# A change to a kernel

A Trainium2 kernel in raw Bass. Each change is traced through the code before it is run; then its result is given, and at the end why.

## The inputs

From the reference program:

~~~python
kernel_name = 'mk_xattn_seq_d4_seqx_r8_c7be42'
~~~

The reference program's inputs, by name, type and shape:

~~~text
x: float32 [32, 128, 128]
ctx_1024: float32 [32, 128, 128]
itok_BxS2_4_31999: int32 [32, 128]
ctxb_2048x64: float32 [32, 128, 64]
mask_BxS2_bf1: bool [32, 128]
mask_BxS_ik0: int32 [32, 128]
L0_xattn_sa_wq: float32 [128, 1024]
L0_xattn_sa_bq: float32 [1024]
L0_xattn_sa_wk: float32 [128, 1024]
L0_xattn_sa_bk: float32 [1024]
L0_xattn_sa_wv: float32 [128, 1024]
L0_xattn_sa_bv: float32 [1024]
L0_xattn_sa_wo: float32 [1024, 128]
L0_xattn_sa_bo: float32 [128]
L0_xattn_ca_wq: float32 [128, 1024]
L0_xattn_ca_bq: float32 [1024]
L0_xattn_ca_wk: float32 [128, 1024]
L0_xattn_ca_bk: float32 [1024]
L0_xattn_ca_wv: float32 [128, 1024]
L0_xattn_ca_bv: float32 [1024]
L0_xattn_ca_wo: float32 [1024, 128]
L0_xattn_ca_bo: float32 [128]
L0_xattn_ffn_w1: float32 [128, 512]
L0_xattn_ffn_b1: float32 [512]
L0_xattn_ffn_w2: float32 [512, 128]
L0_xattn_ffn_b2: float32 [128]
L0_xattn_ln1_g: float32 [128]
L0_xattn_ln1_b: float32 [128]
L0_xattn_ln2_g: float32 [128]
L0_xattn_ln2_b: float32 [128]
L0_xattn_ln3_g: float32 [128]
L0_xattn_ln3_b: float32 [128]
L1_xattn_Wq: float32 [128, 128]
L1_xattn_bq: float32 [128]
L1_xattn_Wk: float32 [128, 128]
L1_xattn_bk: float32 [128]
L1_xattn_Wv: float32 [128, 128]
L1_xattn_bv: float32 [128]
L2_xattn_e_wq: float32 [128, 128]
L2_xattn_e_wk: float32 [128, 128]
L2_xattn_e_wv: float32 [128, 128]
L2_xattn_e_wm: float32 [128, 128]
L2_xattn_e_w1: float32 [128, 256]
L2_xattn_e_w2: float32 [256, 128]
L2_xattn_e_g1: float32 [128]
L2_xattn_e_b1: float32 [128]
L2_xattn_e_g2: float32 [128]
L2_xattn_e_b2: float32 [128]
L2_xattn_d_wq0: float32 [128, 128]
L2_xattn_d_wk0: float32 [128, 128]
L2_xattn_d_wv0: float32 [128, 128]
L2_xattn_d_wm0: float32 [128, 128]
L2_xattn_d_wq1: float32 [128, 128]
L2_xattn_d_wk1: float32 [128, 128]
L2_xattn_d_wv1: float32 [128, 128]
L2_xattn_d_wm1: float32 [128, 128]
L2_xattn_d_w1: float32 [128, 256]
L2_xattn_d_w2: float32 [256, 128]
L2_xattn_d_g0: float32 [128]
L2_xattn_d_b0: float32 [128]
L2_xattn_d_g1: float32 [128]
L2_xattn_d_b1: float32 [128]
L2_xattn_d_g2: float32 [128]
L2_xattn_d_b2: float32 [128]
L3_xattn_A: float32 [64, 64]
L3_xattn_Bmat: float32 [128, 64]
L3_xattn_Cmat: float32 [64, 128]
L3_xattn_W_in: float32 [128, 128]
L3_xattn_b_in: float32 [128]
L3_xattn_W_qkv: float32 [384, 128]
L3_xattn_b_qkv: float32 [384]
L3_xattn_W_o: float32 [128, 128]
L3_xattn_b_o: float32 [128]
L3_xattn_W_prog: float32 [128, 64]
L3_xattn_b_prog: float32 [128]
L3_xattn_g1: float32 [128]
L3_xattn_beta1: float32 [128]
L3_xattn_g2: float32 [128]
L3_xattn_beta2: float32 [128]
~~~

## The kernel

This version passes the check below. Parts that the changes do not touch are left out, as marked.

~~~python
from contextlib import ExitStack
import numpy as np
import concourse.bass as bass
from concourse import mybir
F32 = mybir.dt.float32
BF16 = mybir.dt.bfloat16
I32 = mybir.dt.int32
U8 = mybir.dt.uint8
ALU = mybir.AluOpType
ACT = mybir.ActivationFunctionType
AX = mybir.AxisListType
B, T, E = 32, 128, 128
G = 4
GROUPS = B // G
GT = G * T
H0, D0 = 16, 64
C0 = H0 * D0 // 128
H1, D1 = 16, 8
H2, D2 = 8, 16
H3, D3 = 8, 16
FC0 = 4
FC2 = 2
NS = 64
NP = 64
BIG = 2.0 ** 100
SMALL = {"l1": (H1 // 4, D1 + 1), "l3": (H3 // 4, D3 + 1)}
SMALL_UNITS = G * (H1 + H3) // 4
UNITS = C0 * G // 2
def main_steps():
    steps = [[("in", 0)], [("in", 1)], [("sa", "k", 0)], [("sa", "q", 0)]]
    steps += [[("sa", "v", 0, b)] for b in range(G)]
    def attention(tag):
        for s in range(UNITS + 4):
            c = s // 2 + 1
            first = [(tag, "s", s)] if s < UNITS else []
            if c < C0:
                first.append((tag, "qk"[s % 2 == 0], c))
            elif tag == "sa" and s < UNITS + 2:
                first.append(("ca", "v", 0, s - UNITS + 2))
            second = [(tag, "scale", s - 1)] if 1 <= s <= UNITS else []
            if 2 <= s < UNITS + 2:
                second.append((tag, "t", s - 2))
            third = [(tag, "o", (s - 4) // 2)] if s >= 4 and s % 2 else []
            if tag == "sa" and s % 2 and s < 2 * G:
                third.append((tag, "v", 1, s // 2))
            steps.extend(x for x in (first, third, second) if x)
    attention("sa")
    steps.append([("ln1", "y")])
    steps += [[("ca", "v", 1, b)] for b in range(G)]
    steps += [[("ln1", "norm"), ("ca", "k", 0)], [("ln1", "n")], [("ca", "q", 0)]]
# ... lines 51 to 53 left out
    steps += [[("ln3", "y")], [], [], [("ln3", "norm")], [("ln3", "n")]]
    return steps
MAIN_STEPS = main_steps()
NO_FILL = ("scale", "norm")
IDLE = 1
BUSY = {"ln2": 16, "ln3": 16, "end": 12}
PAIRS = {tag: per * G // 2 for tag, (per, _) in SMALL.items()}
SIDE_AT = (1, 1, 4, 5, 7, 11, 13, 14, 15, 18, 18, 21, 23, 24, 24, 29, 30, 31, 33, 35, 35, 37, 38, 38, 39,
# ... lines 62 to 64 left out
SIDE_STEPS = len(SIDE_AT)
SETUP_STEPS = 9
SETUP_AT = [n * len(MAIN_STEPS) // SETUP_STEPS for n in range(SETUP_STEPS)]
# ... lines 68 to 71 left out
        self.bank = {name: bank for name, bank, _ in fills}
# ... lines 73 to 79 left out
        self.before, last = {}, {}
        for name, bank, _ in fills:
# ... lines 82 to 85 left out
    for item in (x for step in MAIN_STEPS for x in step if x[1] not in NO_FILL):
# ... lines 87 to 107 left out
    def attention(tag):
        per = SMALL[tag][0] // 2
        for j in range(PAIRS[tag] + 1):
            if j < PAIRS[tag]:
                order.extend(((tag, "s", 2 * j + n), 5 + n, "A") for n in range(2))
            if j and j % per == 0:
                order.append(((tag, "o", j // per - 1), 7, "D"))
            if j < PAIRS[tag]:
                order.extend(((tag, "t", 2 * j + n), 5 + n, "AD"[n]) for n in range(2))
# ... lines 117 to 132 left out
MAIN, SIDE = Stream(main_fills()), Stream(side_fills())
MAIN_LN = ("ln1", "ln2", "ln3")
SIDE_LN = ("en", "enf", "d0", "d1", "d1f", "b3", "x3", "z3")
RESIDUALS = ("en", "enf", "d0", "d1", "d1f")
COLUMNS = ("L0_xattn_sa_bo", "L0_xattn_ca_bo", "L0_xattn_ffn_b2", "L0_xattn_sa_bq", "L0_xattn_sa_bk",
           "L0_xattn_ca_bq", "L0_xattn_ca_bk", "L0_xattn_ffn_b1")
VECTORS = ("L0_xattn_ln1_g", "L0_xattn_ln1_b", "L0_xattn_ln2_g", "L0_xattn_ln2_b", "L0_xattn_ln3_g",
# ... lines 140 to 143 left out
COLUMN_WIDTH = {n: {"bo": 1, "b2": 1, "b1": FC0}.get(n[-2:], C0) for n in COLUMNS}
COLUMN_WIDTH["L3_xattn_b_qkv"] = 3
COLUMN_WIDTH.update({n: 1 for n in VECTORS})
COLUMN_AT, NCOLS = {}, 0
# ... lines 148 to 150 left out
GB = {"ln1": ("L0_xattn_ln1_g", "L0_xattn_ln1_b"), "ln2": ("L0_xattn_ln2_g", "L0_xattn_ln2_b"),
# ... lines 152 to 156 left out
SQUARES = ("L2_xattn_e_wq", "L2_xattn_e_wk", "L2_xattn_e_wv", "L2_xattn_e_wm", "L2_xattn_d_wq0",
# ... lines 158 to 160 left out
TURNED = (("L1_xattn_Wq", 128, 128, 0), ("L1_xattn_Wk", 128, 128, 0), ("L1_xattn_Wv", 128, 128, 0),
# ... lines 162 to 164 left out
TURN = {(n, r0): k for k, (n, _, _, r0) in enumerate(TURNED)}
PT = 3
MAIN_VSTEPS = 43
SIDE_VSTEPS = 41
SETUP_FIRST = 8
SETUP_VSTEPS = 18
FINAL_STEPS = 4
FINAL_BLOCKS = T // FINAL_STEPS
FINAL_GROUPS = [(n, 4) for n in range(0, FINAL_BLOCKS - 4, 4)] + [(FINAL_BLOCKS - 4, 3), (FINAL_BLOCKS - 1, 1)]
class Pass:
    def __init__(self, g):
        self.g = g
    def at(self, each, n):
        return self.g * each + n
def interleave(main, side, at=SIDE_AT):
    taken = 0
    for n, _ in enumerate(main):
        while side is not None and taken < len(at) and at[taken] <= n:
            next(side)
            taken += 1
    assert side is None or next(side, "end") == "end"
def alone(stream):
    return sum(1 for _ in stream)
def build_program(nc, I, out):
    with ExitStack() as ctx:
        def sb(name, shape, dt=F32):
            return ctx.enter_context(nc.sbuf_tensor(name, shape, dt))
        def sem(name):
            return ctx.enter_context(nc.semaphore(name))
        ps = ctx.enter_context(nc.psum_tensor("ps", [128, 8, 512], F32))
        ident = sb("ident", [128, 128])
        ident_h = sb("ident_h", [128, 128], BF16)
# ... lines 197 to 204 left out
        minus_half = sb("minus_half", [128, G])
        w_qkv = {t: sb(f"w_qkv_{t}", [128, 3, H0 * D0]) for t in ("sa", "ca")}
        w_o = {t: sb(f"w_o_{t}", [128, C0, E]) for t in ("sa", "ca")}
        bv_all = {t: sb(f"bv_all_{t}", [128, H0 * D0]) for t in ("sa", "ca")}
        w_f1 = sb("w_f1", [128, FC0 * 128])
        w_f2 = sb("w_f2", [128, FC0, E])
# ... lines 211 to 216 left out
        col_all = sb("col_all", [128, NCOLS])
        cols = {n: col_all[:, COLUMN_AT[n]:COLUMN_AT[n] + w] for n, w in COLUMN_WIDTH.items()}
        qkvb = cols["L3_xattn_b_qkv"]
        l1_bv = sb("l1_bv", [128, 128])
        l1_neg_bv = sb("l1_neg_bv", [128, 128])
        l3_bo = sb("l3_bo", [128, 1])
        scaled_bq = {t: sb(f"scaled_bq_{t}", [128, C0]) for t in ("sa", "ca")}
        x_in = sb("x_in", [128, G, E])
        c_in = sb("c_in", [128, G, E])
        valid_in = sb("valid_in", [128, GT], U8)
        skip_in = sb("skip_in", [128, GT], I32)
        cT = sb("cT", [128, GT])
        main_residual = sb("main_residual", [128, GT])
        xT = {n: sb("xT_" + n, [128, GT]) for n in ("a", "b")}
        queries = sb("queries", [128, 2, GT])
        keys = sb("keys", [128, 2, 2, GT])
        headsT = sb("headsT", [128, C0, GT])
        hidden = headsT[:, 0:FC0, :]
        values = sb("values", [128, 2, G, H0 * D0 // 2])
        mask_sa = sb("mask_sa", [128, G, T], BF16)
        mask_ca = sb("mask_ca", [128, G, T], BF16)
        row_ok = {"sa": sb("row_ok_sa", [128, G]), "ca": sb("row_ok_ca", [128, G])}
        neg_max = sb("neg_max", [128, 2, 4])
        probs = sb("probs", [128, 3, 512])
        probsT = sb("probsT", [128, PT, 512])
        prob_sums = sb("prob_sums", [128, 3, 4])
        inv = sb("inv", [128, 3, 4])
        col_rows = headsT[0:NCOLS, 0, 0:128]
        stats = sb("stats", [128, 3, G, 6])
        meanvar = sb("meanvar", [128, 3, G, 2])
        var_eps = sb("var_eps", [128, 3, G])
        rstd = sb("rstd", [128, 3, G])
        main_normed = sb("main_normed", [128, G, E])
        scratch = sb("scratch", [128, 1])
        pool_scratch = sb("pool_scratch", [128, 8])
        x_side = sb("x_side", [128, GT])
        c_side = sb("c_side", [128, GT])
        qT = sb("qT", [128, GT])
        attend = qT
        kx = sb("kx", [128, 4, GT])
        l1v = sb("l1v", [128, G, H1, D1 + 1])
        l2v = sb("l2v", [128, G, 129])
        l3v = sb("l3v", [128, G, H3, D3 + 1])
        x1T = sb("x1T", [128, GT])
        x_bias = sb("x_bias", [128, GT])
        encT = sb("encT", [128, GT])
        c2T = encT
        s_max = sb("s_max", [128, 2, 4])
# ... lines 265 to 267 left out
        l2z = sb("l2z", [128, 2, 2 * H2])
        tok = sb("tok", [128, GT])
        tokT = kx[:, 3, :]
        k0, neg_q = s_probsT[:, 0, :], s_probsT[:, 1, :]
# ... lines 272 to 299 left out
        filled = {MAIN: sem("filled_main"), SIDE: sem("filled_side")}
        emptied = {(MAIN, "A"): sem("emptied_main_scalar"), (MAIN, "D"): sem("emptied_main_vector"),
                   (SIDE, "A"): sem("emptied_side_scalar"), (SIDE, "D"): sem("emptied_side_vector")}
        main_step, side_step = sem("main_step"), sem("side_step")
        max_ready = {MAIN: sem("max_ready_main"), SIDE: sem("max_ready_side")}
        scaled = sem("scaled")
# ... lines 306 to 319 left out
        def v1(name):
            return cols[name]
        def bank(st, name):
            return ps[:, st.bank[name], :]
        def wait_filled(eng, i, st, name):
            eng.wait_ge(filled[st], i.at(st.fills, st.fill[name]))
        def wait_emptied(eng, i, st, name):
            by = st.by[name]
            eng.wait_ge(emptied[st, by], i.at(st.total[by], st.rank[name]))
        def wait_all_emptied(eng, i, st, names):
            last = {}
            for name in names:
                by = st.by[name]
                last[by] = max(last.get(by, 0), st.rank[name])
            for by, rank in last.items():
                eng.wait_ge(emptied[st, by], i.at(st.total[by], rank))
        def passes(eng, main, side, setup):
            interleave(main(Pass(0)), setup, SETUP_AT)
            for g in range(1, GROUPS):
                interleave(main(Pass(g)), side(Pass(g - 1)))
            assert alone(side(Pass(GROUPS - 1))) == SIDE_STEPS
        n_first, n_ca, n_rest, n_const = [0], [0], [0], [0]
        @block.sync
        def _(sp):
            def load(s, n, dst, src):
                sp.dma_start(dst, src).then_inc(s, 16)
                n[0] += 16
            def load_inputs(g):
                for dst, name in ((x_in, "x"), (c_in, "ctx_1024")):
                    sp.dma_start(dst[:, :, :], I[name][g * G:g * G + G, :, :].rearrange("g t e -> t g e")).then_inc(group_in, 16)
            def load_valid(g):
                m = I["mask_BxS2_bf1"].rearrange("b t -> (b t)")[g * GT:g * GT + GT].partition_broadcast(128)
                sp.dma_start(valid_in[:, :], m).then_inc(group_in, 16)
            def load_skip(g):
                m = I["mask_BxS_ik0"].rearrange("b t -> (b t)")[g * GT:g * GT + GT].partition_broadcast(128)
                sp.dma_start(skip_in[:, :], m).then_inc(skip_loaded, 16)
# ... lines 356 to 392 left out
            for n, (first, blocks) in enumerate(FINAL_GROUPS):
                sp.wait_ge(fin_copy, n + 1)
                rows = fin_rows[:, first // 4, (first % 4) * E:(first % 4 + blocks) * E].rearrange("p (k e) -> p k e", e=E)
                for s in range(FINAL_STEPS):
                    sp.dma_start(o[s, :, first:first + blocks, :], rows[s * B:s * B + B, :, :]).then_inc(stored, 16)
            sp.wait_ge(stored, 16 * FINAL_STEPS * len(FINAL_GROUPS))
        @block.gpsimd
        def _(pool):
            P = nc.gpsimd
            step = [0]
            def link(ins):
                step[0] += 1
                ins.then_inc(consts_ready, 1)
                pool.wait_ge(consts_ready, step[0])
            def select(m, op, fill, base, pattern, mult):
                link(P.affine_select(out=m, in_=m, compare_op=op, fill=fill, base=base, pattern=pattern,
                                     channel_multiplier=mult))
            def band(m, n, width):
                link(P.memset(m, 1.0))
                select(m, ALU.is_ge, 0.0, 0, [[-width, n]], 1)
                select(m, ALU.is_ge, 0.0, width - 1, [[width, n]], -1)
            link(P.memset(ident[:, :], 0.0))
            select(ident[:, :], ALU.not_equal, 1.0, 0, [[-1, 128]], 1)
            link(P.memset(main_normed[:, 0, :], 0.0))
            select(main_normed[:, 0, :], ALU.is_ge, -BIG, 0, [[-1, 128]], 1)
            band(head16[:, :], 8, 16)
            band(head8[:, :], 16, 8)
            link(P.memset(mean_col[:, :], 1.0 / T))
            link(P.memset(minus_half[:, :], -0.5))
            link(P.memset(keys[64:128, :, 0, :], 0.0))
            link(P.memset(keys[0:64, :, 1, :], 0.0))
            link(P.memset(l1v[:, :, :, D1:D1 + 1], 1.0))
            link(P.memset(l2v[:, :, 128:129], 1.0))
            link(P.memset(l3v[:, :, :, D3:D3 + 1], 1.0))
            link(P.memset(w_b[:, 0:NS], 0.0))
            link(P.memset(states[:, 0, :], 0.0))
            n_const[0] = step[0]
            def carry_wait(n):
                P.tensor_tensor(pool_scratch[:, n:n + 1], minus_half[:, 0:1], minus_half[:, 0:1], ALU.mult)
            def root(i, st, tag, slot):
                tags = MAIN_LN if st is MAIN else SIDE_LN
                pool.wait_ge(stats_ready[st], i.at(len(tags), tags.index(tag) + 1))
                P.tensor_tensor(rstd[:, slot, :], var_eps[:, slot, :], minus_half[:, :], ALU.pow).then_inc(rstd_ready[st], 1)
            def main(i):
                kept = {("in", 0): ("a", "sa_bo"), ("ln1", "n"): ("b", "ca_bo"), ("ln2", "n"): ("a", "ffn_b2")}
                for step in MAIN_STEPS:
                    for item in step:
                        if item[1] == "y":
                            root(i, MAIN, item[0], 0)
                        if item in kept:
                            x, bias = kept[item]
                            wait_emptied(pool, i, MAIN, item)
                            carry_wait(5 + [*kept].index(item))
                            P.tensor_scalar(main_residual[:, :], xT[x][:, :], v1("L0_xattn_" + bias), None,
                                            ALU.add).then_inc(main_residual_ready, 1)
                    yield
            def side(i):
                def keep_residual(k, src, b):
                    carry_wait(3 + k)
                    P.tensor_scalar(residual[:, :], src, v1(b), None, ALU.add).then_inc(residual_ready, 1)
                pool.wait_ge(handed, i.at(1, 1))
                yield
                carry_wait(2)
                P.tensor_scalar(c2T[:, :], c_side[:, :], 2.0, None, ALU.mult).then_inc(keys_ready, 1)
                wait_emptied(pool, i, SIDE, ("l1", "q"))
                P.tensor_tensor(x_bias[:, :].rearrange("p (g r) -> p g r", g=G),
                                x_side[:, :].rearrange("p (g r) -> p g r", g=G),
                                l1_bv[:, :].unsqueeze(1).broadcast_to([128, G, 128]), ALU.add)
                P.tensor_tensor(qT[:, :], neg_q, attend[:, :], ALU.mult).then_inc(queries_ready, 1)
                yield
                for _ in range(IDLE):
# ... lines 464 to 510 left out
        def _(pe):
            mm = nc.tensor.matmul
            pe.wait_ge(consts_ready, n_const[0])
            pe.wait_ge(loaded_first, n_first[0])
            nc.tensor.transpose(ps[:, 5, 0:NCOLS], col_rows[:, :], ident[0:NCOLS, 0:NCOLS]).then_inc(setup_filled, 1)
            def keep_busy(halves, unused=0):
                for n in range(0, halves, 2):
                    width = 256 * min(2, halves - n)
                    mm(ps[:, unused, 0:width], ident_h[:, :], ident_h[:, :].unsqueeze(1).broadcast_to([128, width // 128, 128]),
                       start=True, stop=True)
            def while_waiting(i, halves):
                if i.g == GROUPS - 1:
                    keep_busy(halves)
            def turn4(st, name, src):
                for b in range(G):
                    last = nc.tensor.transpose(bank(st, name)[:, b * 128:b * 128 + 128], src(b), ident[:, :])
                last.then_inc(filled[st], 1)
            def one(st, name, lhs, rhs):
                mm(bank(st, name)[0:lhs.shape[-1], :], lhs, rhs, start=True, stop=True).then_inc(filled[st], 1)
            def sums(st, tag, terms):
                for b in range(G):
                    dst = bank(st, (tag, "y"))[:, b * 128:b * 128 + 128]
                    todo = list(terms(b))
                    for n, (l, r) in enumerate(todo):
                        last = mm(dst, l, r, start=(n == 0), stop=(n == len(todo) - 1))
                last.then_inc(filled[st], 1)
            def norm_turn(i, st, tag, slot):
                if st is SIDE:
                    while_waiting(i, 20)
                wait_emptied(pe, i, st, (tag, "y"))
                turn4(st, (tag, "n"), lambda b: normed[slot][:, b, :])
            def token(x, b):
                return x[:, b * T:b * T + T]
            def before_filling(i, item, *needed):
                held = [MAIN.before[item]] if MAIN.before[item] is not None else []
                wait_all_emptied(pe, i, MAIN, held + list(needed))
            def project(i, item):
                tag, kind, n = item[:3]
                x = {"sa": xT["a"], "ca": xT["b"] if kind == "q" else cT}[tag]
                if item == ("ca", "v", 0, 0):
                    pe.wait_ge(loaded_ca, n_ca[0])
                needed = {("sa", "k", 0): [("in", 0), ("in", 1)], ("ca", "q", 0): [("ln1", "n")]}
                before_filling(i, item, *needed.get(item, []))
                if kind == "v":
                    one(MAIN, item, token(x, item[3]), w_qkv[tag][:, 2, n * 512:n * 512 + 512])
                else:
                    one(MAIN, item, w_qkv[tag][:, "qk".index(kind), n * 128:n * 128 + 128], x[:, :])
            def scores(i, item):
                tag, _, u = item
                c, b0 = u // 2, 2 * (u % 2)
                before_filling(i, item, (tag, "k", c), (tag, "q", c))
                for n in range(2):
                    at = slice((b0 + n) * T, (b0 + n) * T + T)
                    mm(bank(MAIN, item)[:, n * 256:n * 256 + 256], queries[:, c % 2, at], keys[:, c % 2, :, at],
                       start=(n == 0), stop=False, skip_group_check=True)
                mask = (mask_sa if tag == "sa" else mask_ca)[:, b0:b0 + 2, :]
                mm(bank(MAIN, item), ident_h[:, :], mask.unsqueeze(2).broadcast_to([128, 2, 2, T]),
                   start=False, stop=True, skip_group_check=True).then_inc(filled[MAIN], 1)
            def turn(i, item):
                tag, _, u = item
                before_filling(i, item)
                pe.wait_ge(scaled, i.at(2 * UNITS, u + 1 + (0 if tag == "sa" else UNITS)))
                for h in range(4):
                    last = nc.tensor.transpose(bank(MAIN, item)[:, h * 128:h * 128 + 128],
                                               probs[:, u % 3, h * 128:h * 128 + 128], ident[:, :])
                last.then_inc(filled[MAIN], 1)
            def outputs(i, item):
                tag, _, c = item
                first_use = [(tag, "v", c // 4, b) for b in range(G)] if c % 4 == 0 else []
                before_filling(i, item, (tag, "t", 2 * c), (tag, "t", 2 * c + 1), *first_use)
                for b in range(G):
                    u, n = 2 * c + b // 2, b % 2
                    for h in range(2):
                        at = (c % 4) * 128 + 64 * h
                        last = mm(bank(MAIN, item)[64 * h:64 * h + 64, b * T:b * T + T], values[:, c // 4, b, at:at + 64],
                                  probsT[:, u % PT, (2 * n + h) * 128:(2 * n + h) * 128 + 128], start=True, stop=True)
                last.then_inc(filled[MAIN], 1)
            def main(i):
                for step in MAIN_STEPS:
                    for item in step:
                        tag, kind = item[:2]
                        if tag == "in":
                            if kind == 0:
                                pe.wait_ge(group_in, i.at(48, 48))
                            turn4(MAIN, item, lambda b: (c_in if kind else x_in)[:, b, :])
                        elif tag == "ffn":
                            before_filling(i, item, ("ln2", "n"))
                            one(MAIN, item, w_f1[:, kind * 128:kind * 128 + 128], xT["a"][:, :])
                        elif kind in ("q", "k", "v"):
                            if item == ("sa", "v", 0, 0):
                                pe.wait_ge(masks_taken, i.at(1, 1))
                            project(i, item)
                        elif kind == "s":
                            scores(i, item)
                        elif kind == "t":
                            turn(i, item)
                        elif kind == "o":
                            outputs(i, item)
                        elif kind == "y":
                            pe.wait_ge(main_residual_ready, i.at(3, MAIN_LN.index(tag) + 1))
                            if tag == "ln3":
                                before_filling(i, item, *[("ffn", c) for c in range(FC0)])
                                sums(MAIN, tag, lambda b: [(token(hidden[:, c, :], b), w_f2[:, c, :]) for c in range(FC0)]
                                     + [(token(main_residual, b), ident[:, :])])
                            else:
                                t = "sa" if tag == "ln1" else "ca"
                                before_filling(i, item, *[(t, "o", c) for c in range(C0)])
                                sums(MAIN, tag, lambda b: [(token(headsT[:, c, :], b), w_o[t][:, c, :]) for c in range(C0)]
                                     + [(token(main_residual, b), ident[:, :])])
                        elif kind == "n":
                            if tag in BUSY:
                                keep_busy(BUSY[tag], 3)
                            before_filling(i, item, (tag, "y"))
                            turn4(MAIN, item, lambda b: main_normed[:, b, :])
                            if tag == "ln3":
                                keep_busy(BUSY["end"], 3)
                                wait_emptied(pe, i, MAIN, item)
                    yield
            def attention_small(i, tag, value):
                per, d1 = SMALL[tag]
                features = 128 // per
                def scores(j):
                    for n in range(2):
                        if j:
                            wait_emptied(pe, i, SIDE, (tag, "t", 2 * j - 2 + n))
                    for n in range(2):
                        u = 2 * j + n
                        b, q = u // per, u % per
                        part = slice(features * q, features * q + features)
                        mm(bank(SIDE, (tag, "s", u)), qT[part, b * T:b * T + T],
                           kx[part, :, b * T:b * T + T], start=True, stop=True).then_inc(filled[SIDE], 1)
                def outputs(j):
                    b = 2 * j // per
                    for n in range(2):
                        u = 2 * j + n
                        q = u % per
                        wait_emptied(pe, i, SIDE, (tag, "t", u))
                        if q == 0 and b:
                            wait_emptied(pe, i, SIDE, (tag, "o", b - 1))
                        for h in range(4):
                            at = (q * 4 + h) * d1
                            last = mm(bank(SIDE, (tag, "o", b))[:, at:at + d1], s_probsT[:, n, h * 128:h * 128 + 128],
                                      value[:, b, q * 4 + h, :], start=True, stop=True)
                    if q == per - 1:
                        last.then_inc(filled[SIDE], 1)
                for j in range(PAIRS[tag]):
                    scores(j)
# ... lines 658 to 662 left out
                    for n in range(2):
                        wait_emptied(pe, i, SIDE, (tag, "s", 2 * j + n))
                        for h in range(4):
                            last = nc.tensor.transpose(bank(SIDE, (tag, "t", 2 * j + n))[:, h * 128:h * 128 + 128],
                                                       s_probs[:, n, h * 128:h * 128 + 128], ident[:, :])
                        last.then_inc(filled[SIDE], 1)
                    yield
                outputs(PAIRS[tag] - 1)
                yield
                wait_emptied(pe, i, SIDE, (tag, "o", G - 1))
            def token_values(name, src, w):
                for b in range(G):
                    last = mm(bank(SIDE, name)[:, b * 128:b * 128 + 128], token(src, b), w, start=True, stop=True)
                last.then_inc(filled[SIDE], 1)
            def wT(n, r0=0):
                return turned[:, TURN[n, r0], :]
            def side(i):
# ... lines 680 to 692 left out
                for blk, q_src, kv_src in (("en", c2T, c2T), ("d0", x1T, x1T), ("d1", x_side, encT)):
                    def w(k):
                        return w_sq[:, SQUARES.index(L2W[blk].format(k)), :]
# ... lines 696 to 698 left out
                    for k in "kv":
                        for b in range(G):
                            last = mm(bank(SIDE, (blk, k))[:, b * 128:b * 128 + 128], token(kv_src, b), w(k),
                                      start=True, stop=True)
                        last.then_inc(filled[SIDE], 1)
                    yield
                    yield
# ... lines 706 to 708 left out
                    for b in range(G):
                        last = mm(bank(SIDE, (blk, "kv", b // 2))[:, (b % 2) * 129:(b % 2) * 129 + 129],
                                  l2k[:, b * 128:b * 128 + 128], l2v[:, b, :], start=True, stop=True)
                        if b % 2:
                            last.then_inc(filled[SIDE], 1)
                    yield
                    while_waiting(i, 4)
                    for n in range(2):
                        wait_emptied(pe, i, SIDE, (blk, "kv", n))
                    for b in range(G):
                        last = mm(bank(SIDE, (blk, "o", b // 2))[:, (b % 2) * 136:(b % 2) * 136 + 136],
                                  token(qT, b), kvb[:, b, :], start=True, stop=True)
                        if b % 2:
                            last.then_inc(filled[SIDE], 1)
                    yield
                    while_waiting(i, 6)
# ... lines 725 to 794 left out
            def setup_side():
# ... lines 796 to 809 left out
                mm(ps[:, 6, 0:B], turned[0:NP, TURN["L3_xattn_W_prog", 0], :], prog_mean, start=True, stop=True)
                mm(ps[:, 7, 0:1], wT("L3_xattn_W_o"), qkvb[:, 2:3], start=True, stop=True).then_inc(setup_filled, 1)
                yield
                pe.wait_ge(setup_emptied, 3)
# ... lines 814 to 816 left out
            def scan_step(k):
                if k > 1:
                    pe.wait_ge(scan_silu, k - 1)
                mm(ps[:, k % 2, 0:B], aT, scan_in[:, k - 1, :], start=True, stop=True).then_inc(scan_mm, 1)
            def final_rows(x, j):
                return x[:, j * FINAL_STEPS:(j + 1) * FINAL_STEPS, :].rearrange("p t b -> p (t b)")
            def final_bank(j):
                n = max(n for n, (first, _) in enumerate(FINAL_GROUPS) if first <= j)
                at = (j - FINAL_GROUPS[n][0]) * E
                return n, ps[:, 2 + n % 2, at:at + E]
            def final_states(j):
                n, dst = final_bank(j)
                if j == FINAL_GROUPS[n][0] and n >= 2:
                    pe.wait_ge(fin_copy, n - 1)
                mm(dst, final_rows(scan_in, j), w_c[:, :], start=True, stop=False)
            def final_residual(j):
                n, dst = final_bank(j)
                last = mm(dst, final_rows(x2_all, j), ident[:, :], start=False, stop=True, is_transpose=True)
                if j == sum(FINAL_GROUPS[n]) - 1:
                    last.then_inc(fin_mm, 1)
# ... lines 837 to 849 left out
        def _(act):
            A = nc.scalar.activation
            act.wait_ge(setup_step, SETUP_FIRST)
            def take(i, st, name, dst, fn, view=None, width=512, **kw):
                wait_filled(act, i, st, name)
                s = bank(st, name)[:, 0:width]
                A(dst, view(s) if view else s, fn, **kw).then_inc(emptied[st, "A"], 1)
            def exps(i, st, tag, before, u, src_max, dst, sums=None):
                act.wait_ge(max_ready[st], i.at(2 * UNITS if st is MAIN else SMALL_UNITS, before + u + 1))
                for h in range(4):
                    last = A(dst[:, u % dst.shape[1], h * 128:h * 128 + 128], bank(st, (tag, "s", u))[:, h * 128:h * 128 + 128],
                             ACT.Exp, bias=src_max[:, u % 2, h:h + 1], scale=1.0,
                             **({} if sums is None else {"accum_out": sums[:, u % 3, h:h + 1]}))
                last.then_inc(emptied[st, "A"], 1)
            def main(i):
                for step in MAIN_STEPS:
                    for item in step:
                        if item[1] in NO_FILL or MAIN.by[item] == "D":
                            continue
                        tag, kind = item[:2]
                        if tag == "in":
                            take(i, MAIN, item, (cT if kind else xT["a"])[:, :], ACT.Copy)
                        elif tag == "ffn":
                            take(i, MAIN, item, hidden[:, kind, :], ACT.Relu,
                                 bias=cols["L0_xattn_ffn_b1"][:, kind:kind + 1], scale=1.0)
                        elif kind == "q":
                            c = item[2]
                            take(i, MAIN, item, queries[:, c % 2, :], ACT.Identity,
                                 bias=scaled_bq[tag][:, c:c + 1], scale=D0 ** -0.5)
                        elif kind == "k":
                            c = item[2]
                            wait_filled(act, i, MAIN, item)
                            for h in range(2):
                                rows_of = slice(64 * h, 64 * h + 64)
                                last = A(keys[rows_of, c % 2, h, :], bank(MAIN, item)[rows_of, :], ACT.Identity,
                                         bias=cols[f"L0_xattn_{tag}_bk"][rows_of, c:c + 1], scale=1.0)
                            last.then_inc(emptied[MAIN, "A"], 1)
                        elif kind == "s":
                            exps(i, MAIN, tag, 0 if tag == "sa" else UNITS, item[2], neg_max, probs, prob_sums)
                        elif kind == "o":
                            take(i, MAIN, item, headsT[:, item[2], :], ACT.Copy)
                        elif kind == "t":
                            take(i, MAIN, item, probsT[:, item[2] % PT, :], ACT.Copy)
                    yield
            def attention_small(i, tag, before):
                for j in range(PAIRS[tag]):
                    for n in range(2):
                        exps(i, SIDE, tag, before, 2 * j + n, s_max, s_probs)
                    yield
                    yield
                    take(i, SIDE, (tag, "t", 2 * j), s_probsT[:, 0, :], ACT.Copy)
                    yield
                yield
            def spread(i, name, fn, quad, quad_b):
                wait_filled(act, i, SIDE, name)
                for j in range(4):
                    last = A(kx[:, j, :], bank(SIDE, name), fn, bias=quad_b[:, j:j + 1], scale=quad[:, j:j + 1])
                last.then_inc(emptied[SIDE, "A"], 1)
            def side(i):
                spread(i, ("l1", "k"), ACT.Relu, quad8, quad8_b)
# ... lines 910 to 957 left out
        def _(dve):
            V = nc.vector
            count = {setup_step: 0, main_step: 0, side_step: 0}
            each = {setup_step: SETUP_VSTEPS, main_step: MAIN_VSTEPS, side_step: SIDE_VSTEPS}
            def link(i, s, ins):
                count[s] += 1
                ins.then_inc(s, 1)
                dve.wait_ge(s, i.at(each[s], count[s]))
# ... lines 966 to 977 left out
            def setup_side():
# ... lines 979 to 993 left out
                V.tensor_scalar(quad16_b[:, :], quad16[:, :], qkvb[:, 1:2], None, ALU.mult)
                V.tensor_scalar(l3_bo[:, :], ps[:, 7, 0:1], v1("L3_xattn_b_o"), None, ALU.add).then_inc(setup_emptied, 1)
                yield
            def take(i, st, name, fn):
                wait_filled(dve, i, st, name)
                fn(bank(st, name)).then_inc(emptied[st, "D"], 1)
            def maxes(i, st, tag, u, dst):
                wait_filled(dve, i, st, (tag, "s", u))
                V.tensor_reduce(dst[:, u % 2, :], bank(st, (tag, "s", u)).rearrange(
                    "p (h k) -> p h k", h=4), AX.X, ALU.max, negate=True).then_inc(max_ready[st], 1)
            def moments(i, st, tag, slot, step):
                wait_filled(dve, i, st, (tag, "y"))
                for b in range(G):
                    last = V.bn_stats(stats[:, slot, b, :], bank(st, (tag, "y"))[:, b * 128:b * 128 + 128])
                link(i, step, last)
                V.memset(scratch[:, 0:1], 0.0)
                for b in range(G):
                    last = V.bn_aggr(meanvar[:, slot, b, :], stats[:, slot, b, :])
                link(i, step, last)
                V.tensor_scalar(var_eps[:, slot, :].unsqueeze(2), meanvar[:, slot, :, 1:2], 1e-12 if st is MAIN else 1e-5,
                                None, ALU.add).then_inc(stats_ready[st], 1)
            def normalise(i, st, tag, slot):
                tags = MAIN_LN if st is MAIN else SIDE_LN
                dve.wait_ge(rstd_ready[st], i.at(len(tags), tags.index(tag) + 1))
                for b in range(G):
                    last = V.tensor_scalar(normed[slot][:, b, :], bank(st, (tag, "y"))[:, b * 128:b * 128 + 128],
                                           meanvar[:, slot, b, 0:1], rstd[:, slot, b:b + 1], ALU.subtract, ALU.mult)
                last.then_inc(emptied[st, "D"], 1)
            def gain(i, st, tag, dst):
                g, b = (v1(n) for n in GB[tag])
                if tag in RESIDUALS:
                    dve.wait_ge(residual_ready, i.at(len(RESIDUALS), RESIDUALS.index(tag) + 1))
                    take(i, st, (tag, "n"), lambda s: V.scalar_tensor_tensor(
                        out=dst, in0=s, scalar=g, in1=residual[:, :], op0=ALU.mult, op1=ALU.add))
                else:
                    take(i, st, (tag, "n"), lambda s: V.tensor_scalar(dst, s, g, b, ALU.mult, ALU.add))
            def scale_probs(i, item):
                tag, _, u = item
                b0 = 2 * (u % 2)
                wait_emptied(dve, i, MAIN, (tag, "s", u))
                link(i, main_step, V.reciprocal(inv[:, u % 3, :], prob_sums[:, u % 3, :]))
                for n in range(2):
                    p = probs[:, u % 3, n * 256:n * 256 + 256].rearrange("p (h k) -> p h k", h=2)
                    last = V.scalar_tensor_tensor(out=p, in0=p, scalar=row_ok[tag][:, b0 + n:b0 + n + 1],
                                                  in1=inv[:, u % 3, 2 * n:2 * n + 2].unsqueeze(2).broadcast_to([128, 2, T]),
                                                  op0=ALU.mult, op1=ALU.mult)
                last.then_inc(scaled, 1)
            def make_masks(i):
                dve.wait_ge(group_in, i.at(48, 48))
                link(i, main_step, V.tensor_scalar(mask_ca[:, :, :].rearrange("p g t -> p (g t)"), valid_in[:, :], 0.0, -BIG,
                                                   ALU.is_equal, ALU.mult))
                link(i, main_step, V.tensor_tensor(mask_sa[:, :, :], mask_ca[:, :, :],
                                                   causal[:, :].unsqueeze(1).broadcast_to([128, G, T]), ALU.min))
                for t, m in (("sa", mask_sa), ("ca", mask_ca)):
                    link(i, main_step, V.tensor_reduce(row_ok[t][:, :], m[:, :, :], AX.X, ALU.max))
                    last = V.tensor_scalar(row_ok[t][:, :], row_ok[t][:, :], -1.0, None, ALU.is_ge)
                    if t == "sa":
                        link(i, main_step, last)
                last.then_inc(masks_taken, 1)
                dve.wait_ge(masks_taken, i.at(1, 1))
            def main(i):
                count[main_step] = 0
                make_masks(i)
                for step in MAIN_STEPS:
                    for item in step:
                        if item[1] not in NO_FILL + ("s",) and MAIN.by[item] == "A":
                            continue
                        tag, kind = item[:2]
                        if tag == "in":
                            take(i, MAIN, item, lambda s: V.tensor_copy((cT if kind else xT["a"])[:, :], s))
                        elif tag == "ffn":
                            take(i, MAIN, item, lambda s: V.tensor_scalar(
                                hidden[:, kind, :], s, cols["L0_xattn_ffn_b1"][:, kind:kind + 1], 0.0, ALU.add, ALU.max))
                        elif kind == "s":
                            maxes(i, MAIN, tag, item[2], neg_max)
                        elif kind == "q":
                            c = item[2]
                            take(i, MAIN, item, lambda s: V.tensor_scalar(
                                queries[:, c % 2, :], s, cols[f"L0_xattn_{tag}_bq"][:, c:c + 1], D0 ** -0.5, ALU.add, ALU.mult))
                        elif kind == "k":
                            c = item[2]
                            wait_filled(dve, i, MAIN, item)
                            for h in range(2):
                                rows_of = slice(64 * h, 64 * h + 64)
                                last = V.tensor_scalar(keys[rows_of, c % 2, h, :], bank(MAIN, item)[rows_of, :],
                                                       cols[f"L0_xattn_{tag}_bk"][rows_of, c:c + 1], None, ALU.add)
                            last.then_inc(emptied[MAIN, "D"], 1)
                        elif kind == "v":
                            o, b = item[2:]
                            take(i, MAIN, item, lambda s: V.tensor_tensor(
                                values[:, o, b, :], s, bv_all[tag][:, o * 512:o * 512 + 512], ALU.add))
                        elif kind == "t":
                            take(i, MAIN, item, lambda s: V.tensor_copy(probsT[:, item[2] % PT, :], s))
                        elif kind == "scale":
                            scale_probs(i, item)
                        elif kind == "o":
                            take(i, MAIN, item, lambda s: V.tensor_copy(headsT[:, item[2], :], s))
                        elif kind == "y":
                            moments(i, MAIN, tag, 0, main_step)
                        elif kind == "norm":
                            normalise(i, MAIN, tag, 0)
                        elif kind == "n":
                            gain(i, MAIN, tag, xT["a" if tag == "ln2" else "b"][:, :])
                    yield
                assert count[main_step] == MAIN_VSTEPS, count
            def hand_over(i):
                wait_emptied(dve, i, MAIN, ("ln3", "n"))
                V.tensor_scalar(x_side[:, :], xT["b"][:, :], 1.0, None, ALU.mult)
                V.tensor_scalar(c_side[:, :], cT[:, :], 1.0, None, ALU.mult)
                dve.wait_ge(skip_loaded, i.at(16, 16))
                V.tensor_scalar(attend[:, :], skip_in[:, :], 0.0, D1 ** -0.5, ALU.not_equal, ALU.mult).then_inc(handed, 1)
            def attention_small(i, tag):
                per, d1 = SMALL[tag]
                heads, d = 4 * per, d1 - 1
                def divide(b):
                    wait_filled(dve, i, SIDE, (tag, "o", b))
                    o = bank(SIDE, (tag, "o", b))[:, 0:heads * d1].rearrange("p (h d) -> p h d", d=d1)
                    link(i, side_step, V.reciprocal(s_inv[:, b % 2, 0:heads].unsqueeze(2), o[:, :, d:d1]))
                    at = slice(b * T, b * T + T)
                    last = V.tensor_tensor(tok[:, at].rearrange("p (h d) -> p h d", d=d), o[:, :, 0:d],
                                           s_inv[:, b % 2, 0:heads].unsqueeze(2).broadcast_to([128, heads, d]), ALU.mult)
                    if tag == "l1":
                        link(i, side_step, last)
                        last = V.tensor_tensor(x1T[:, at], tok[:, at], x_bias[:, at], ALU.add)
                    last.then_inc(emptied[SIDE, "D"], 1)
                for j in range(PAIRS[tag]):
                    for n in range(2):
# ... lines 1121 to 1129 left out
            def side(i):
                count[side_step] = 0
                wait_filled(dve, i, SIDE, ("l1", "q"))
                dve.wait_ge(handed, i.at(1, 1))
                V.tensor_scalar(neg_q, bank(SIDE, ("l1", "q")), v1("L1_xattn_bq"), 0.0, ALU.add, ALU.max).then_inc(emptied[SIDE, "D"], 1)
                take(i, SIDE, ("l1", "v"), lambda s: V.tensor_tensor(
                    l1v[:, :, :, 0:D1], s.rearrange("p (g h d) -> p g h d", g=G, h=H1),
# ... lines 1137 to 1142 left out
                for n, blk in enumerate(("en", "d0", "d1")):
                    both = (((blk, "q"), qT[:, :]), ((blk, "k"), l2k[:, :]))
                    for m, (name, _) in enumerate(both):
                        wait_filled(dve, i, SIDE, name)
                        V.tensor_scalar(neg[m], bank(SIDE, name), 0.0, None, ALU.min).then_inc(neg_ready, 1)
                    yield
                    for m, (name, dst) in enumerate(both):
                        dve.wait_ge(exp_ready, i.at(6, 2 * n + m + 1))
                        V.scalar_tensor_tensor(out=dst, in0=bank(SIDE, name), scalar=0.0, in1=expn[m],
                                               op0=ALU.max, op1=ALU.add).then_inc(emptied[SIDE, "D"], 1)
                    yield
                    for m in range(2):
# ... lines 1155 to 1161 left out
                        V.tensor_tensor(kvb[:, 2 * m:2 * m + 2, 128:136], s[:, :, 128:129].broadcast_to([128, 2, 8]),
                                        head16[:, :].unsqueeze(1).broadcast_to([128, 2, 8]), ALU.mult).then_inc(emptied[SIDE, "D"], 1)
                    yield
                    for m in range(2):
# ... lines 1166 to 1171 left out
                        V.tensor_tensor(tok[:, 2 * m * 128:2 * m * 128 + 256].rearrange("p (g h d) -> p g h d", g=2, d=D2),
                                        s[:, :, 0:128].rearrange("p g (h d) -> p g h d", d=D2),
                                        z.unsqueeze(3).broadcast_to([128, 2, H2, D2]), ALU.mult).then_inc(emptied[SIDE, "D"], 1)
                    yield
                    yield
# ... lines 1177 to 1214 left out
                def group(n):
                    return slice(i.g * n, i.g * n + n)
# ... lines 1217 to 1234 left out
def kernel(**inputs):
# ... lines 1236 to 1239 left out
    for name, a in inputs.items():
# ... lines 1241 to 1246 left out
        aps[name] = nc.dram_tensor(f"in_{name}", a.shape, mybir.dt.from_np(a.dtype), kind="ExternalInput").ap()
    out = nc.dram_tensor("out_0", (B, T, E), F32, kind="ExternalOutput").ap()
# ... lines 1249 to 1252 left out
~~~

## The check

Each version is built for the chip and then run in the instruction-level simulator with its race detector on. The run must end, and the outputs must be finite and agree with the reference within bounds. A version can fail by a data race, a semaphore race, a deadlock, NaN or inf, wrong values, a read of memory that it has not written, or a refusal by the build. The simulator fills memory that was never written with NaN and refuses most reads of bytes that still belong to an earlier tile. The race detector takes semaphore waits and drains, with what follows from them, as order. Queue order serves between TensorE's matmuls and transposes, except in the row-tile case below; on another engine it does not order a compute instruction's write after an earlier compute instruction's read, whatever the distance. It also counts as data races, when nothing orders them, two engines on one PSUM bank and 32-partition quadrant, reads included; two matmuls from different row tiles of one tiling mode into one bank and quadrant; and two Pool instructions in which different Q7 cores both read or both write the same 16 partitions, the cores being counted from each operand's start partition. A wait on an engine's compute instruction covers its earlier compute instructions. Most reads of SBUF or PSUM bytes last written under another tensor's name are refused, padding included.

## Change 1, to the kernel above

~~~diff
--- before.py
+++ after.py
@@ -32,7 +32,7 @@
     def attention(tag):
         for s in range(UNITS + 4):
             c = s // 2 + 1
-            first = [(tag, "s", s)] if s < UNITS else []
+            first = [(tag, "s", s), (tag, "s", s + 1)] if s < UNITS and s % 2 == 0 else []
             if c < C0:
                 first.append((tag, "qk"[s % 2 == 0], c))
             elif tag == "sa" and s < UNITS + 2:
@@ -229,7 +229,7 @@
         main_residual = sb("main_residual", [128, GT])
         xT = {n: sb("xT_" + n, [128, GT]) for n in ("a", "b")}
         queries = sb("queries", [128, 2, GT])
-        keys = sb("keys", [128, 2, 2, GT])
+        keys = sb("keys", [128, 2, GT])
         headsT = sb("headsT", [128, C0, GT])
         hidden = headsT[:, 0:FC0, :]
         values = sb("values", [128, 2, G, H0 * D0 // 2])
@@ -237,7 +237,7 @@
         mask_ca = sb("mask_ca", [128, G, T], BF16)
         row_ok = {"sa": sb("row_ok_sa", [128, G]), "ca": sb("row_ok_ca", [128, G])}
         neg_max = sb("neg_max", [128, 2, 4])
-        probs = sb("probs", [128, 3, 512])
+        probs = sb("probs", [128, 4, 512])
         probsT = sb("probsT", [128, PT, 512])
         prob_sums = sb("prob_sums", [128, 3, 4])
         inv = sb("inv", [128, 3, 4])
@@ -419,8 +419,6 @@
             band(head8[:, :], 16, 8)
             link(P.memset(mean_col[:, :], 1.0 / T))
             link(P.memset(minus_half[:, :], -0.5))
-            link(P.memset(keys[64:128, :, 0, :], 0.0))
-            link(P.memset(keys[0:64, :, 1, :], 0.0))
             link(P.memset(l1v[:, :, :, D1:D1 + 1], 1.0))
             link(P.memset(l2v[:, :, 128:129], 1.0))
             link(P.memset(l3v[:, :, :, D3:D3 + 1], 1.0))
@@ -557,33 +555,39 @@
                     one(MAIN, item, w_qkv[tag][:, "qk".index(kind), n * 128:n * 128 + 128], x[:, :])
             def scores(i, item):
                 tag, _, u = item
-                c, b0 = u // 2, 2 * (u % 2)
-                before_filling(i, item, (tag, "k", c), (tag, "q", c))
-                for n in range(2):
-                    at = slice((b0 + n) * T, (b0 + n) * T + T)
-                    mm(bank(MAIN, item)[:, n * 256:n * 256 + 256], queries[:, c % 2, at], keys[:, c % 2, :, at],
-                       start=(n == 0), stop=False, skip_group_check=True)
-                mask = (mask_sa if tag == "sa" else mask_ca)[:, b0:b0 + 2, :]
-                mm(bank(MAIN, item), ident_h[:, :], mask.unsqueeze(2).broadcast_to([128, 2, 2, T]),
-                   start=False, stop=True, skip_group_check=True).then_inc(filled[MAIN], 1)
+                if u % 2:
+                    return
+                c = u // 2
+                before_filling(i, item)
+                before_filling(i, (tag, "s", u + 1), (tag, "k", c), (tag, "q", c))
+                mask = (mask_sa if tag == "sa" else mask_ca)[:, :, :]
+                for h in range(2):
+                    mm(bank(MAIN, (tag, "s", u + h)), ident_h[:, :], mask, start=True, stop=False, skip_group_check=True)
+                for b in range(G):
+                    for h in range(2):
+                        rows_of = slice(64 * h, 64 * h + 64)
+                        last = mm(bank(MAIN, (tag, "s", u + h))[:, b * T:b * T + T], queries[rows_of, c % 2, b * T:b * T + T],
+                                  keys[rows_of, c % 2, b * T:b * T + T], start=False, stop=(b == G - 1), skip_group_check=True)
+                        if b == G - 1:
+                            last.then_inc(filled[MAIN], 1)
             def turn(i, item):
                 tag, _, u = item
                 before_filling(i, item)
                 pe.wait_ge(scaled, i.at(2 * UNITS, u + 1 + (0 if tag == "sa" else UNITS)))
                 for h in range(4):
                     last = nc.tensor.transpose(bank(MAIN, item)[:, h * 128:h * 128 + 128],
-                                               probs[:, u % 3, h * 128:h * 128 + 128], ident[:, :])
+                                               probs[:, u % 4, h * 128:h * 128 + 128], ident[:, :])
                 last.then_inc(filled[MAIN], 1)
             def outputs(i, item):
                 tag, _, c = item
                 first_use = [(tag, "v", c // 4, b) for b in range(G)] if c % 4 == 0 else []
                 before_filling(i, item, (tag, "t", 2 * c), (tag, "t", 2 * c + 1), *first_use)
                 for b in range(G):
-                    u, n = 2 * c + b // 2, b % 2
                     for h in range(2):
+                        u = 2 * c + h
                         at = (c % 4) * 128 + 64 * h
                         last = mm(bank(MAIN, item)[64 * h:64 * h + 64, b * T:b * T + T], values[:, c // 4, b, at:at + 64],
-                                  probsT[:, u % PT, (2 * n + h) * 128:(2 * n + h) * 128 + 128], start=True, stop=True)
+                                  probsT[:, u % PT, b * T:b * T + T], start=True, stop=True)
                 last.then_inc(filled[MAIN], 1)
             def main(i):
                 for step in MAIN_STEPS:
@@ -879,11 +883,8 @@
                         elif kind == "k":
                             c = item[2]
                             wait_filled(act, i, MAIN, item)
-                            for h in range(2):
-                                rows_of = slice(64 * h, 64 * h + 64)
-                                last = A(keys[rows_of, c % 2, h, :], bank(MAIN, item)[rows_of, :], ACT.Identity,
-                                         bias=cols[f"L0_xattn_{tag}_bk"][rows_of, c:c + 1], scale=1.0)
-                            last.then_inc(emptied[MAIN, "A"], 1)
+                            A(keys[:, c % 2, :], bank(MAIN, item), ACT.Identity,
+                              bias=cols[f"L0_xattn_{tag}_bk"][:, c:c + 1], scale=1.0).then_inc(emptied[MAIN, "A"], 1)
                         elif kind == "s":
                             exps(i, MAIN, tag, 0 if tag == "sa" else UNITS, item[2], neg_max, probs, prob_sums)
                         elif kind == "o":
@@ -1029,14 +1030,11 @@
                     take(i, st, (tag, "n"), lambda s: V.tensor_scalar(dst, s, g, b, ALU.mult, ALU.add))
             def scale_probs(i, item):
                 tag, _, u = item
-                b0 = 2 * (u % 2)
                 wait_emptied(dve, i, MAIN, (tag, "s", u))
                 link(i, main_step, V.reciprocal(inv[:, u % 3, :], prob_sums[:, u % 3, :]))
-                for n in range(2):
-                    p = probs[:, u % 3, n * 256:n * 256 + 256].rearrange("p (h k) -> p h k", h=2)
-                    last = V.scalar_tensor_tensor(out=p, in0=p, scalar=row_ok[tag][:, b0 + n:b0 + n + 1],
-                                                  in1=inv[:, u % 3, 2 * n:2 * n + 2].unsqueeze(2).broadcast_to([128, 2, T]),
-                                                  op0=ALU.mult, op1=ALU.mult)
+                for b in range(G):
+                    p = probs[:, u % 4, b * T:b * T + T]
+                    last = V.tensor_scalar(p, p, inv[:, u % 3, b:b + 1], row_ok[tag][:, b:b + 1], ALU.mult, ALU.mult)
                 last.then_inc(scaled, 1)
             def make_masks(i):
                 dve.wait_ge(group_in, i.at(48, 48))
@@ -1073,11 +1071,8 @@
                         elif kind == "k":
                             c = item[2]
                             wait_filled(dve, i, MAIN, item)
-                            for h in range(2):
-                                rows_of = slice(64 * h, 64 * h + 64)
-                                last = V.tensor_scalar(keys[rows_of, c % 2, h, :], bank(MAIN, item)[rows_of, :],
-                                                       cols[f"L0_xattn_{tag}_bk"][rows_of, c:c + 1], None, ALU.add)
-                            last.then_inc(emptied[MAIN, "D"], 1)
+                            V.tensor_scalar(keys[:, c % 2, :], bank(MAIN, item), cols[f"L0_xattn_{tag}_bk"][:, c:c + 1],
+                                            None, ALU.add).then_inc(emptied[MAIN, "D"], 1)
                         elif kind == "v":
                             o, b = item[2:]
                             take(i, MAIN, item, lambda s: V.tensor_tensor(
~~~

### Trace

1. Hunks in order.
   - `main_steps`: even s now lists `(tag,"s",s)` and `(tag,"s",s+1)`; odd s lists no score. The fill order and possibly the step count change.
   - `keys`: [128,2,2,GT] becomes [128,2,GT]. `probs`: three slots become four.
   - Pool: the two zero memsets of `keys` go.
   - `scores`: an even u fills the banks of u and u+1, with the mask first, then K=64 products. An odd u returns.
   - `turn`: reads `probs[:, u % 4]`.
   - `outputs`: unit is 2c+h and column block is b.
   - ACT "k" and DVE "k": one 128-partition write instead of two halves.
   - `scale_probs`: four `tensor_scalar` with two pointer scalars.

2. Layout. UNITS = 8*4//2 = 16 and C0 = 8. Before, unit u held two batches by two heads; now u = 2c+h holds head h of chunk c for four batches. Scores write `b * T` columns of bank `(tag,"s",u + h)`. `exps` and `maxes` work on four blocks of 128, now the batches. `scale_probs` uses `inv[:, u % 3, b:b + 1]` and `row_ok[tag][:, b:b + 1]`. `turn` turns each block, and `outputs` reads `probsT[:, u % PT, b * T:...]` with u = 2c+h and V columns `(c % 4) * 128 + 64 * h`. For c=5, h=1: unit 11, V columns 192 to 255 of half 1, output rows 64 to 127. The pairing is consistent.

3. Could zero rows of `keys` still be needed? The product now takes `rows_of` 0:64 or 64:128 from both operands, so each head contracts only its own 64 features. All 128 partitions of a slot are written by the single k take before the read. The removed memsets took only their own links with them; `n_const[0] = step[0]` recounts. Closed for the printed readers; aliases in lines 272 to 299 are unseen.

4. PSUM accumulation. The mask matmul has `start=True` and covers 512 columns, one bank. Per the Trainium skill's PSUM page it clears the bank's bits and sets those it writes. Four later matmuls with `start=False` each add to 128 columns. Masked entries are -2^100 plus a small score, which the fp32 sum absorbs; unmasked are 0 plus the score. No second start occurs in either bank while its group is open.

5. Are different row tiles writing one bank? h=0 uses rows 0 to 63 and writes only bank u; h=1 uses rows 64 to 127 and writes only bank u+1. The mask is a full 128-row matmul, another tiling mode, so the check's rule on row tiles of one mode does not reach it. K=64 starts at partitions 0 and 64, legal positions. Closed if u and u+1 have distinct banks; `main_fills` is partly left out.

6. Semaphore counts. h=0 at b=3 increments `filled` first, h=1 at b=3 next. The fill list has s(u), s(u+1) adjacent, matching the ranks, and the odd call returns without an increment. Could the second matmul's increment come first? The Trainium skill's TensorE page states that matmuls start and complete in program order, even across tiles. That closes it.

7. Deadlock? At u=0 PE waits for k0 and q0, filled earlier. At u=2, c=1: k1 was listed at s=0 and q1 at s=1. At u=14, c=7: k7 at s=12, q7 at s=13. DVE then does maxes(u), maxes(u+1); ACT does both exps. `before_filling(i, (tag, "s", u + 1), ...)` waits on an earlier occupant. Only an allocation giving both scores the same bank would block, since it would wait on the unfilled u. The allocation is not printed; nothing printed shows this.

8. `probs` slots. exps(u+1), u even, reuses slot of u-3: for u=4, exps(5) writes slot 1, read by turn(1), which is in step group s=3. ACT waits `max_ready` for 5, DVE had waited `filled` for s5, and PE issued that after turn(1). The wait covers earlier PE work. exps(4) over turn(0), at s=2, closes likewise. For u=14, exps(15) overwrites unit 11's slot, turned at s=13.

9. `prob_sums` keeps three slots. exps(5) overwrites slot 2 of unit 2. scale(2) stands at s=3 and maxes(5) at s=4 on DVE, so `max_ready` for 5 covers the reciprocal. exps(3) over unit 0: scale(0) is at s=1, maxes(3) at s=2. Closed. `inv` is rewritten after three units; the reciprocal link of the unit between covers the older `tensor_scalar` reads.

10. `neg_max` has two slots. maxes(4) overwrites unit 2's: scale(2) at s=3 waited `emptied` of s2. But maxes(5) overwrites unit 3's, while scale(3) comes at s=4 after the scores. Does anything order exps(3) before maxes(5)? maxes(5) waits for `filled` of s5, and PE first waited for k2 and q2. ACT runs exps(2), exps(3) at s=2, before k2. If k2 or q2 is emptied by ACT, its count covers exps(3). Otherwise the bank history must do it: between s3 and s5 lie k2, t0, q2, in "sa" a v, t1, s4. Side takes banks 5 to 7 in `side_fills`, leaving five for main. With a rotation over five, or with scores alternating over two, s3's bank is refilled no later than s5, and that fill waits on its `emptied`. The assignment is left out, so this closes only conditionally.

11. `probsT` with PT=3: t3 writes slot 0 at s=5, after o0 at the same s, because `third` precedes `second`. For t5, o1 at s=7 precedes. PE order and `filled` close both; this schedule is unchanged.

12. Step count. In "ca" at s=15, c = 8 and `first` was `[("ca","s",15)]`; now it is empty and dropped. In "sa" s=15 still carries `("ca","v",0,1)`. MAIN_STEPS loses one entry. SETUP_AT scales with the length. `SIDE_AT` is fixed and its tail is omitted; `assert side is None or next(side, "end") == "end"` would trip at build only if its last entry was the former last index. The last printed steps are idle or ln3 steps, so this is possible but not shown.

13. DVE links: masks 5, scale 32, moments 6, total 43, equal to MAIN_VSTEPS. `tensor_scalar` has two fp32 [128,1] pointers of one dtype, in place on the same slice with equal patterns, after `wait_emptied` and the inv link. Legal; the last increment `scaled` covers the earlier three.

14. Key reuse: k(c+1) is taken into slot (c+1)%2 after its own `filled`, which PE issues after scores c-1 and c. q is the same. Space: keys shrink by 4096 bytes, probs grow by 2048.

15. Weighing. Nothing printed gives a certain failure. Ranked open risks: the lost step against the tail of `SIDE_AT` (build), then the shared bank of u and u+1, then the order of `neg_max` in step 10. The riskiest new access is the odd unit's write to `neg_max`, closed by the wait on `filled` of the odd score together with PE's `before_filling` of k, q and bank occupants. The forecast is a pass, with those unseen lines as the reserve.

Verdict before the run: it passes the check (chance of passing: 70 in 100).

### Result

The version passed the check. It also gave the right result on a Trainium2 chip.

## Why change 1 passed

A near version failed with a data race:

~~~text
RaceCondition: Single-core race (core 0)
WRITE(probs) without proper synchronization with prior op READ(probs) which is PE instruction #40, but this WRITE is only synchronized with PE instructions through #38.
Prior Instruction I-755 :  PE Matmult wait:S[scaled]>=1 out=[dt.float32@ps_set+1024:[[4096, 128], [1, 128]]] in=[dt.float32@ident_set:[[128, 128], [1, 128]], dt.float32@probs_set:[[1536, 128], [1, 128]]] start_tensor_calc=True stop_tensor_calc=True is_transpose=True tile_size=(128, 128) tile_position=(0, 0) 
[cut]
~~~

From that version to this one:

~~~diff
--- before.py
+++ after.py
@@ -238,5 +238,5 @@
         row_ok = {"sa": sb("row_ok_sa", [128, G]), "ca": sb("row_ok_ca", [128, G])}
         neg_max = sb("neg_max", [128, 2, 4])
-        probs = sb("probs", [128, 3, 512])
+        probs = sb("probs", [128, 4, 512])
         probsT = sb("probsT", [128, PT, 512])
         prob_sums = sb("prob_sums", [128, 3, 4])
@@ -577,5 +577,5 @@
                 for h in range(4):
                     last = nc.tensor.transpose(bank(MAIN, item)[:, h * 128:h * 128 + 128],
-                                               probs[:, u % 3, h * 128:h * 128 + 128], ident[:, :])
+                                               probs[:, u % 4, h * 128:h * 128 + 128], ident[:, :])
                 last.then_inc(filled[MAIN], 1)
             def outputs(i, item):
@@ -1034,5 +1034,5 @@
                 link(i, main_step, V.reciprocal(inv[:, u % 3, :], prob_sums[:, u % 3, :]))
                 for b in range(G):
-                    p = probs[:, u % 3, b * T:b * T + T]
+                    p = probs[:, u % 4, b * T:b * T + T]
                     last = V.tensor_scalar(p, p, inv[:, u % 3, b:b + 1], row_ok[tag][:, b:b + 1], ALU.mult, ALU.mult)
                 last.then_inc(scaled, 1)
~~~

The easiest place to break is the reuse of a `probs` slot. An even step now issues both scores in `first`, ahead of the turn in `second`.

With three slots, `exps` of unit 3 writes slot 0. It waits on `max_ready`, whose maximum waited on `filled` of score 3. PE issues scores 2 and 3 at s=2, before turn(0) in the same s, so that chain does not cover turn(0). The near version's message fits: a transpose waiting `S[scaled]>=1` reads the start of `probs_set` with row stride 1536 (three slots), and the write is ordered only through PE #38, not #40. The message does not name the writer; unit 3's Exp is likely.

With `probs` at [128, 4, 512], `exps` follows through `u % dst.shape[1]`, and `turn` and `scale_probs` use `u % 4`. Slot 0 is next written by unit 4, whose score is issued at s=4, after turn(0) at s=2. Slot 1 is next written by unit 5, also scored at s=4, after turn(1) at s=3. At the end, unit 15 reuses unit 11's slot, turned at s=13 and scored over at s=14.

The deciding rule is the check's: a wait on an engine's compute instruction covers that one and its earlier compute instructions, not its later ones.

The trace in hindsight. Step 8 decided it: it shows each reused `probs` slot was turned before the new score that its Exp waits for, exactly what the near version lacks. Its counts stand on recount: 43 DVE links, turn(1) at s=3, unit 11 turned at s=13, 4096 bytes saved against 2048 added. Steps 5, 7, 10 and 12 rested partly on left-out lines (`main_fills`, `side_fills`, the tail of `SIDE_AT`). The pass settles for the checker that the two scores' banks do not block, that maxes(5) is ordered after exps(3), and that the lost step does not trip the assert; which line orders `neg_max` stays unseen. Step 15 called the odd unit's write to `neg_max` the riskiest new access and closed, though step 10 had closed it only conditionally; the near run points at `probs`.

To carry over. When two producers are issued together ahead of an older consumer on the same queue, recount the slots of every ring they feed: if the wait on the newer producer is the only order, that producer must be issued after the last read of the reused slot.
